# A change to a kernel

A Trainium2 kernel in raw Bass. Each change is traced through the code before it is run; then its result is given, and at the end why.

## The inputs

From the reference program:

~~~python
kernel_name = 'mk_hybrid_d1_jaxref_r4_308dd6'
~~~

The reference program's inputs, by name, type and shape:

~~~text
L0_attn_a_x: float32 [2, 1024, 512]
L0_attn_a_w_qkv: float32 [512, 8192]
L0_attn_a_w_z: float32 [512, 4096]
L0_attn_a_w_b: float32 [512, 32]
L0_attn_a_w_a: float32 [512, 32]
L0_attn_a_conv_w: float32 [4, 8192]
L0_attn_a_dt_bias: float32 [32]
L0_attn_a_A_log: float32 [32]
L0_attn_a_norm_w: float32 [128]
L0_attn_a_w_out: float32 [4096, 512]
L0_attn_b_A_log: float32 [512, 16]
L0_attn_b_x_proj_w: float32 [32, 512]
L0_attn_b_x_proj_b: float32 [32]
L0_attn_b_dt_proj_w: float32 [512, 512]
L0_attn_b_dt_proj_b: float32 [512]
L0_attn_b_out_proj_w: float32 [512, 512]
L0_attn_b_out_proj_b: float32 [512]
L0_ffn_gate_up_packed: int32 [2816, 64]
L0_ffn_gate_up_scales: float16 [4, 2816]
L0_ffn_down_packed: int32 [512, 176]
L0_ffn_down_scales: float16 [11, 512]
~~~

## The kernel

This version passes the check below. Parts that the changes do not touch are left out, as marked.

~~~python
from contextlib import ExitStack
import math
import concourse.bass as bass
from concourse import mybir
F32 = mybir.dt.float32
F16 = mybir.dt.float16
I32 = mybir.dt.int32
ALU = mybir.AluOpType
ACT = mybir.ActivationFunctionType
AX = mybir.AxisListType
P = 128
BANK = 512
B, T, D = 2, 1024, 512
KT = D // P
HK, HV, DK = 16, 32, 128
# ... lines 16 to 21 stand in the diff
NC = T // CHUNK
NH = T // BANK
INNER = 1408
GU = 2 * INNER
OT, IT, HT = GU // P, INNER // P, D // P
# ... lines 27 to 40 stand in the diff
        self.seen = {e: {} for e in ENGINES}
    def counter(self, name):
        return Signal(self.ctx.enter_context(self.nc.semaphore(name)))
    def step(self, engine, issue, after=(), raises=None, by=1):
        waits = []
        for signal, value in [m for m in after if m is not None]:
            if self.seen[engine].get(signal, 0) < value:
                self.seen[engine][signal] = value
                waits.append((signal.sem, value))
        mark = None
# ... lines 51 to 58 stand in the diff
                eng.wait_ge(sem, value)
            made = issue(eng)
            if raises is not None:
                made.then_inc(raises.sem, by)
    def launch(self):
        with self.nc.Block() as block:
            @block.sync
            def _(eng):
                self.play("sync", eng)
            @block.tensor
            def _(eng):
                self.play("tensor", eng)
            @block.vector
            def _(eng):
                self.play("vector", eng)
            @block.scalar
            def _(eng):
                self.play("scalar", eng)
            @block.gpsimd
# ... lines 78 to 94 stand in the diff
        self.s = Schedule(nc, ctx)
# ... lines 96 to 101 stand in the diff
        self.pool_done = self.s.counter("pool_done")
        self.stored = self.s.counter("stored")
        self.loads = {}
    def sb(self, stack, name, shape, dt=F32):
        return stack.enter_context(self.nc.sbuf_tensor(name, shape, dt))
    def take_bank(self):
        i = self.ring[self.ring_at % len(self.ring)]
        self.ring_at += 1
# ... lines 110 to 116 stand in the diff
    def dve(self, issue, after=()):
        return self.s.step("vector", issue, after, self.dve_done)
    def pool(self, issue, after=()):
        return self.s.step("gpsimd", issue, after, self.pool_done)
    def load(self, slot, out, in_, after=()):
        if slot not in self.loads:
            self.loads[slot] = self.s.counter(f"load_{slot}")
        return self.s.step("sync", lambda e: e.dma_start(out, in_), after, self.loads[slot], 16)
    def store(self, out, in_, after=()):
        return self.s.step("sync", lambda e: e.dma_start(out, in_), after, self.stored, 16)
    def matmuls(self, out, pairs, after=()):
        n = len(pairs)
# ... lines 129 to 144 stand in the diff
    def select(ap, pattern, op, base, mult, fill_value, after):
        return m.pool(lambda e: e.affine_select(out=ap, in_=ap, pattern=pattern, compare_op=op,
                                                fill=fill_value, base=base, channel_multiplier=mult), [after])
    k = fill(ident[:, :], 0.0)
    done.append(select(ident[:, :], [[-1, P]], ALU.not_equal, 0, 1, 1.0, k))
# ... lines 150 to 160 stand in the diff
        k = fill(t[:, :], -1.0)
        k = select(v, [[-2 * s, nb], [0, s]], ALU.is_ge, -s, 1, 0.0, k)
        done.append(select(v, [[2 * s, nb], [0, s]], ALU.is_ge, 2 * s - 1, -1, 0.0, k))
        c["neg_mask"][s] = t
    for i, value in enumerate((EPS, LN_EPS, -0.5 * math.log(DK), 1.0)):
        done.append(fill(bias[:, i:i + 1], value))
    c["eps"], c["ln_eps"], c["q_scale"], c["one"] = (bias[:, i:i + 1] for i in range(4))
    c["ready"] = done[-1]
    return c
def layer_norm_T(m, c, x, xn, xnT, stats, after):
    ready = []
# ... lines 172 to 176 left out
        marks.append(m.dve(lambda e, t=t, six=six: e.bn_aggr(moments[:, t, :], six), [k]))
    rstd = stats["rstd"]
    k = m.act(lambda e: e.activation(rstd[:, :], moments[:, :, 1], ACT.Ln, bias=c["ln_eps"]), [marks[-1], c["ready"]])
    k = m.act(lambda e: e.activation(rstd[:, :], rstd[:, :], ACT.Exp, scale=-0.5), [k])
    free = [None, None]
    for t in range(NC):
        scratch = xn[:, t % 2, :]
        k2 = m.dve(lambda e, t=t, o=scratch: e.tensor_scalar(o, x[:, t, :], moments[:, t, 0:1], rstd[:, t:t + 1],
                                                             ALU.subtract, ALU.mult), [k, free[t % 2]])
# ... lines 186 to 191 left out
        done = m.act(lambda e, b=b, t=t: e.copy(xnT[:, :, t * P:(t + 1) * P],
# ... lines 193 to 196 left out
def softplus(m, c, value, tail, after):
    k = m.act(lambda e: e.activation(tail, value, ACT.Abs), after)
    k = m.act(lambda e: e.activation(tail, tail, ACT.Exp, scale=-1.0), [k])
    k = m.act(lambda e: e.activation(tail, tail, ACT.Ln, bias=c["one"]), [k, c["ready"]])
    return m.dve(lambda e: e.scalar_tensor_tensor(value, value, 0.0, tail, ALU.max, ALU.add), [k, *after])
def attention(m, c, dram, x_in, x_out):
    with ExitStack() as st:
        sb = lambda name, shape: m.sb(st, name, shape)
        x = sb("x", [P, NC, D])
        xnT = sb("xnT", [P, KT, T])
        stats = {"six": sb("six", [P, NC, 6]), "moments": sb("moments", [P, NC, 2]), "rstd": sb("rstd", [P, NC])}
        w_ba = sb("w_ba", [P, KT, 2 * HV])
        dt_bias = sb("dt_bias", [P, HV])
        decay_rate = sb("decay_rate", [P, HV])
        gate = sb("gate", [P, NC, 2 * HV])
        gate_tail = sb("gate_tail", [P, NC, 2 * HV])
        gc = sb("gc", [P, HV, NC])
        g_in = sb("g_in", [P, HV, NC])
        gc_beta = sb("gc_beta", [P, HV, NC])
        e_gc = sb("e_gc", [P, HV, NC])
        neg_e_gc = sb("neg_e_gc", [P, HV, NC])
        conv_w = sb("conv_w", [P, TAPS, CONV_DIM // P])
        norm_w = sb("norm_w", [P, 1])
        w_qkv = sb("w_qkv_slots", [P, 2, KT, 4 * P])
        w_z = sb("w_z_unit", [P, KT, REP * P])
        w_out = sb("w_out_unit", [P, REP, D])
        raw = sb("raw", [P, 2, PAD + T])
        conv = sb("conv", [P, 2, T])
        kq = sb("kq", [P, 2, 2, T])
# ... lines 226 to 241 stand in the diff
        u = sb("u", [P, 2, REP, P])
        q_state = sb("q_state", [P, 2, REP, P])
        k_scaled = sb("k_scaled", [P, 2, REP, P])
        xn = o[:, 0, 0:4, :, :].rearrange("p (s a) r w -> p s (a r w)", s=2)
        INV_BANKS, K_BANK, U_BANK, Q_BANK = (2, 3), 4, 5, 6
# ... lines 247 to 249 left out
        lT_i, inv_i, invT_i = inst(lT), inst(inv), inst(invT)
        gc_dram = dram["gc"]
# ... lines 252 to 257 left out
        bank, _ = m.take_bank()
        for i in range(2):
            k2 = m.pe(lambda e, i=i, bank=bank: e.transpose(banks[bank][:, i * P:(i + 1) * P], conv_rows[:, i, :],
                                                            c["ident"][:, :]), [k, c["ready"]], last=i == 1)
        taps_ready = m.act(lambda e, bank=bank: e.copy(conv_w[:, :, :].rearrange("p t n -> p (t n)"),
                                                       banks[bank][:, 0:2 * P]), [k2])
        m.bank_free[bank] = taps_ready
        params = m.load("params", norm_w[:, :], dram["norm_w"].rearrange("(p o) -> p o", o=1))
        rate = m.act(lambda e: e.activation(decay_rate[:, :], decay_rate[:, :], ACT.Exp), [params])
# ... lines 267 to 275 stand in the diff
            _, g = units[n]
            s = n % 2
            src = dram["w_qkv"].rearrange("(k p) c -> p k c", p=P)
# ... lines 279 to 281 left out
        def gates(b, normed):
            bank, bank_free = m.take_bank()
            ps = banks[bank][:, :].rearrange("p (c h) -> p c h", c=NC)
            for t in range(NC):
                k = m.matmuls(ps[:, t, :], [(xnT[:, j, t * P:(t + 1) * P], w_ba[:, j, :]) for j in range(KT)],
                              [*normed, params, bank_free])
            k1 = m.dve(lambda e: e.tensor_scalar(gate[:, :, 0:HV], ps[:, :, 0:HV], -1.0, None, ALU.mult),
                       [k, *free["gates"]])
            k2 = m.dve(lambda e: e.tensor_tensor(gate[:, :, HV:], ps[:, :, HV:],
                                                 dt_bias[:, :].unsqueeze(1).broadcast_to([P, NC, HV]), ALU.add), [k])
            m.bank_free[bank] = k2
            k = softplus(m, c, gate[:, :, :], gate_tail[:, :, :], [k1, k2])
            by_head = lambda ap: ap.rearrange("p c h -> p h c")
            k1 = m.dve(lambda e: e.tensor_tensor(g_in[:, :, :], by_head(gate[:, :, HV:]),
                                                 decay_rate[:, :].unsqueeze(2).broadcast_to([P, HV, NC]), ALU.mult),
                       [k, rate])
            bank, bank_free = m.take_bank()
            ps2 = banks[bank][:, 0:HV * NC]
            k2 = m.matmuls(ps2, [(c["upper"][:, :], g_in[:, :, :].rearrange("p h c -> p (h c)"))],
                           [k1, bank_free, c["ready"]])
            ps3 = ps2.rearrange("p (h c) -> p h c", h=HV)
            k3 = m.dve(lambda e: e.tensor_scalar(gc[:, :, :], ps3, -1.0, None, ALU.mult), [k2])
            m.bank_free[bank] = k3
            k4 = m.dve(lambda e: e.tensor_tensor(gc_beta[:, :, :], gc[:, :, :], by_head(gate[:, :, 0:HV]), ALU.add), [k3])
            k5 = m.act(lambda e: e.activation(e_gc[:, :, :], gc[:, :, :], ACT.Exp), [k3])
            k6 = m.dve(lambda e: e.tensor_scalar(neg_e_gc[:, :, :], e_gc[:, :, :], -1.0, None, ALU.mult), [k5])
            ready["gates", b] = [k4, k5, k6]
            turned = gate_tail[:, :, :].rearrange("p c h -> p (c h)")[:, 0:2 * P].rearrange("p (a w) -> p a w", w=P)
            flat = gc[:, :, :].rearrange("p h c -> p (h c)")
            bank, bank_free = m.take_bank()
            for a in range(2):
                k7 = m.pe(lambda e, a=a, bank=bank: e.transpose(banks[bank][:, a * P:(a + 1) * P],
                                                                flat[:, a * P:(a + 1) * P], c["ident"][:, :]),
                          [k3, bank_free, c["ready"]], last=a == 1)
            k8 = m.act(lambda e, bank=bank: e.copy(turned, banks[bank][:, 0:2 * P].rearrange("p (a w) -> p a w", w=P)),
                       [k7, k])
            m.bank_free[bank] = k8
            dst = gc_dram[b].rearrange("(a h) t -> a h t", a=2)
            for a in range(2):
                ready["gc_dram", b] = m.store(dst[a].rearrange("h (c w) -> (h c) w", w=P), turned[:, a, :], [k8])
        def project(n):
            b, g = units[n]
            s = n % 2
            for part in range(4):
                r = part % 2
                col = (KEY_DIM // P + g, g, 2 * KEY_DIM // P + REP * g, 2 * KEY_DIM // P + REP * g + 1)[part]
                row, acc = raw[:, r, :], conv[:, r, :]
# ... lines 329 to 352 left out
                if part < 2:
                    sq = row[:, PAD:PAD + T]
                    k_sq = m.pool(lambda e, sq=sq, acc=acc: e.tensor_tensor(sq, acc, acc, ALU.mult), [k, taps])
                    for h in range(NH):
                        bank, bank_free = m.take_bank()
                        half = sq[:, h * BANK:(h + 1) * BANK]
                        k2 = m.matmuls(banks[bank][:, :], [(c["ones"][:, :], half)], [k_sq, bank_free, c["ready"]])
                        k2 = m.act(lambda e, half=half, bank=bank: e.activation(half, banks[bank][:, :], ACT.Ln,
                                                                                bias=c["eps"]), [k2])
                        m.bank_free[bank] = k2
                        yield
                    bias = c["q_scale"] if part == 1 else 0.0
# ... lines 365 to 371 left out
                else:
                    free["raw"][r] = taps
                    for q in range(NC // 4):
                        bank, bank_free = m.take_bank()
                        for i in range(4):
                            t = 4 * q + i
                            k2 = m.pe(lambda e, bank=bank, i=i, t=t, acc=acc: e.transpose(
                                banks[bank][:, i * P:(i + 1) * P], acc[:, t * P:(t + 1) * P], c["ident"][:, :]),
                                [k, bank_free], last=i == 3)
                        dst = v_tok[:, s, 4 * q:4 * q + 4, part - 2, :]
                        k3 = m.act(lambda e, dst=dst, bank=bank: e.copy(
                            dst, banks[bank][:, :].rearrange("p (i w) -> p i w", w=P)), [k2, free["v_tok"][s]])
                        m.bank_free[bank] = k3
                        ready["v", n] = k3
                        yield
# ... lines 387 to 397 stand in the diff
                      [k, k1, *ready["gates", b]])
            yield
            k = m.pool(lambda e: e.affine_select(out=decay[:, :, :, :], in_=decay[:, :, :, :],
                                                 pattern=[[0, REP], [0, NC], [1, P]], compare_op=ALU.is_ge,
# ... lines 402 to 408 stand in the diff
            yield
        def within(n):
            s = n % 2
            for t in range(NC):
                cols = slice(t * P, (t + 1) * P)
                bank, bank_free = m.take_bank()
                ps = banks[bank][:, 0:2 * P].rearrange("p (a w) -> p a w", a=2)
                k = m.matmuls(ps, [(kq[:, s, 0, cols], kq[:, s, :, cols])],
                              [ready["k", n], ready["q", n], bank_free])
                for a, dst in ((0, lT), (1, aT)):
                    k2 = m.dve(lambda e, a=a, dst=dst, t=t, ps=ps: e.tensor_tensor(
                        dst[:, t, :, :], ps[:, a, :].unsqueeze(1).broadcast_to([P, REP, P]), decay[:, :, t, :],
                        ALU.mult), [k, ready["decay", n], free["lT"], *free["aT"]])
# ... lines 422 to 428 stand in the diff
                    t = 4 * q + i
                    k = m.pe(lambda e, bank=bank, i=i, t=t: e.transpose(
                        banks[bank][:, i * P:(i + 1) * P], kq[:, s, 0, t * P:(t + 1) * P], c["ident"][:, :]),
                        [bank_free], last=i == 3)
                k = m.act(lambda e, q=q, bank=bank: e.copy(
                    k_tok[:, 4 * q:4 * q + 4, :], banks[bank][:, :].rearrange("p (i w) -> p i w", w=P)),
                    [k, free["k_tok"]])
# ... lines 436 to 456 stand in the diff
                    k2 = m.pe(lambda e, i=i, evens=evens: e.matmul(ps[:, i, :], lt[:, i, :], evens[:, i, :, :],
                                                                  start=True, stop=True),
                              [k, m.bank_free[bank]], last=i == ni - 1)
                    if i % 4 == 3:
                        yield
                mask = c["neg_mask"][s][:, :].unsqueeze(1).broadcast_to([P, ni, P // 2])
                k = m.dve(lambda e, mask=mask: e.tensor_tensor(off[:, half, :, :], ps, mask, ALU.mult),
# ... lines 464 to 475 left out
                if s < 32:
                    k = m.dve(lambda e: e.transpose(ttT.rearrange("p n w -> p (n w)"),
                                                    tt.rearrange("p n w -> p (n w)")), [k])
                else:
                    for q in (0, 64):
                        k = m.dve(lambda e, q=q: e.transpose(ttT[q:q + 32, :, q + 32:q + 64],
                                                             tt[q + 32:q + 64, :, q:q + 32]), [k])
                yield
            h = P // 2
# ... lines 485 to 490 stand in the diff
            for i in range(ni):
                k2 = m.pe(lambda e, i=i: e.matmul(ps[0:h, i, :], off[h:P, half, i, :], ttT[h:P, i, h:P],
                                                  start=True, stop=True), [k], last=i == ni - 1)
            yield
            free["off"][half] = k2
            k = m.act(lambda e: e.copy(ttT[0:h, :, h:P], ps[0:h, :, :]), [k2])
# ... lines 497 to 500 left out
        def scan(n):
            b, g = units[n]
            s = n % 2
            h0 = REP * g
            flat = lambda ap: ap.rearrange("p r w -> p (r w)")
            k_state = [m.dve(lambda e: e.memset(flat(state[:, :, :]), 0.0), [free["state"]])]
            for t in range(NC):
                sl, half = t % 2, t // 4
                cols = slice(t * P, (t + 1) * P)
# ... lines 510 to 513 left out
                k_qs = m.matmuls(flat(qs), [(kq[:, s, 1, cols], flat(state[:, :, :]))],
                                 [m.bank_free[Q_BANK]])
                yield
                for r in range(REP):
                    k_r = m.dve(lambda e, r=r, t=t, sl=sl: e.scalar_tensor_tensor(
                        resid[:, sl, r, :], ks[:, r, :], neg_e_gc[:, h0 + r, t:t + 1], v_tok[:, s, t, r, :],
# ... lines 520 to 526 stand in the diff
                        q_state[:, sl, r, :], qs[:, r, :], ACT.Copy, scale=e_gc[:, h0 + r, t:t + 1]),
                        [k_qs, free["q_state"][sl]])
                m.bank_free[Q_BANK] = k_q
# ... lines 530 to 540 left out
                sps = banks[K_BANK][:, 2 * P:4 * P].rearrange("p (r w) -> p r w", r=REP)
                for r in range(REP):
                    k_s = m.pe(lambda e, r=r, sl=sl: e.matmul(sps[:, r, :], k_scaled[:, sl, r, :], u[:, sl, r, :],
                                                              start=True, stop=True),
                               [k_uc, k_kw, k_r], last=r == REP - 1)
                for r in range(REP):
                    k_a = m.pe(lambda e, r=r, t=t, sl=sl: e.matmul(aps[:, r, :], aT[:, t, r, :], u[:, sl, r, :],
                                                                  start=True, stop=True), [k_uc], last=r == REP - 1)
                free["u"][sl] = k_a
                free["k_scaled"][sl] = k_s
                yield
# ... lines 552 to 573 stand in the diff
            s = n % 2
            k_wz = m.load("w_z", w_z[:, :, :], dram["w_z"].rearrange("(k p) c -> p k c", p=P)[
                :, :, g * REP * P:(g + 1) * REP * P], [free["w_z"]])
# ... lines 577 to 592 stand in the diff
                ps = banks[bank][:, :].rearrange("p (i w) -> p i w", i=2)
                for i in range(2):
                    t = 2 * q + i
# ... lines 596 to 602 stand in the diff
            k = m.dve(lambda e: e.tensor_tensor(o_n, o_n, z[:, :, :, :], ALU.mult), [k, k_o])
            free["z"] = k
            yield
            for t in range(NC):
                sl = t % 2
                bank, bank_free = m.take_bank()
                for r in range(REP):
                    k2 = m.pe(lambda e, bank=bank, r=r, t=t: e.transpose(banks[bank][:, r * P:(r + 1) * P],
                                                                        o_n[:, t, r, :], c["ident"][:, :]),
                              [k, bank_free], last=r == REP - 1)
                k3 = m.act(lambda e, bank=bank, sl=sl: e.activation(
                    oT[:, sl, :, :], banks[bank][:, 0:REP * P].rearrange("p (r w) -> p r w", r=REP), ACT.Copy,
                    scale=norm_w[:, 0:1]), [k2, params, free["oT"][sl]])
# ... lines 616 to 618 left out
                k4 = m.matmuls(banks[bank][:, :], [(oT[:, sl, r, :], w_out[:, r, :]) for r in range(REP)],
                               [k3, k_wo, bank_free])
                free["oT"][sl] = k4
                k5 = m.dve(lambda e, bank=bank, t=t: e.tensor_tensor(x[:, t, :], banks[bank][:, :], x[:, t, :],
                                                                     ALU.add), [k4, ready["x", b]])
                m.bank_free[bank] = k5
                yield
            free["o"][s] = k2
# ... lines 627 to 634 stand in the diff
                for gen in list(live):
                    try:
                        next(gen)
                    except StopIteration:
                        live.remove(gen)
# ... lines 640 to 646 stand in the diff
                                                       [ready["x", b], free["x"], free["xnT"], *free["o"]])][-1:]
# ... lines 648 to 665 stand in the diff
def unpack_weights(m, c, dram, w_gu, w_down):
    with ExitStack() as st:
        sb = lambda name, shape, dt=F32: m.sb(st, name, shape, dt)
        m.ring = list(range(8))
        words_gu = sb("words_gu", [P, OT, D // NIB], I32)
# ... lines 671 to 673 left out
        scale = sb("scale", [P, 2, P])
        wide = IT * P
# ... lines 676 to 678 left out
        top = sb("top", [P, 2, wide])
# ... lines 680 to 685 left out
        for i, n in enumerate((n_gu, n_down)):
            k1 = m.dve(lambda e, i=i, n=n: e.tensor_copy(rows[0:n, i, :], rows16[0:n, i, :]), [k])
# ... lines 688 to 690 left out
            k3 = m.act(lambda e, i=i, n=n, bank=bank: e.copy(scale[:, i, 0:n], m.banks[bank][:, 0:n]), [k2])
# ... lines 692 to 700 left out
        for n, (words, tiles, groups, sc, k_s, dst, at) in enumerate(pieces):
# ... lines 702 to 709 left out
            k1 = m.dve(lambda e, nb=nb, mg=mg: e.tensor_scalar(mg, nb, 7, None, ALU.bitwise_and), [k, slot_free[s]])
            k2 = m.dve(lambda e, vl=vl, mg=mg: e.tensor_scalar(vl, mg, -4.0, 0.0, ALU.add, ALU.max), [k1])
            k3 = m.dve(lambda e, tp=tp, mg=mg: e.tensor_scalar(tp, mg, 7.0, 2.0, ALU.is_ge, ALU.mult), [k1])
            k4 = m.dve(lambda e, vl=vl, mg=mg: e.tensor_tensor(vl, vl, mg, ALU.add), [k2])
            k5 = m.dve(lambda e, vl=vl, tp=tp: e.tensor_tensor(vl, vl, tp, ALU.add), [k3, k4])
            k6 = m.dve(lambda e, tp=tp, nb=nb: e.tensor_scalar(tp, nb, 8.0, 0.5, ALU.is_lt, ALU.subtract), [k5])
# ... lines 716 to 735 left out
def feed_forward(m, c, w_gu, w_down, x_in, x_out, tag):
    with ExitStack() as st:
        sb = lambda name, shape: m.sb(st, f"{name}_{tag}", shape)
# ... lines 739 to 741 left out
        xnT = sb("xnT", [P, KT, T])
        stats = {"six": sb("six", [P, NC, 6]), "moments": sb("moments", [P, NC, 2]), "rstd": sb("rstd", [P, NC])}
        gate = sb("gate", [P, 2, BANK])
        hidden = sb("hidden", [P, 2, IT, BANK])
        squares = sb("squares", [P, D])
# ... lines 747 to 749 left out
        n_gate = n_rms = 0
        for b in range(B):
            k_x = m.load(f"x_{tag}", x[:, :, :], x_in[b].rearrange("(c p) d -> p c d", p=P), [free_x])
            k_n = [k for k in layer_norm_T(m, c, x, xn, xnT, stats, [k_x, free_xnT])][-1]
            for h in range(NH):
                hid = hidden[:, h, :, :]
                cols = slice(h * BANK, (h + 1) * BANK)
                for i in range(IT):
                    ps = []
# ... lines 759 to 766 left out
                    k1 = m.act(lambda e, s=s, bank=ps[0][0]: e.activation(gate[:, s, :], m.banks[bank][:, :], ACT.Silu),
                               [ps[0][1], gate_free[s]])
                    m.bank_free[ps[0][0]] = k1
                    k2 = m.dve(lambda e, s=s, bank=ps[1][0], i=i, hid=hid: e.tensor_tensor(
# ... lines 771 to 773 left out
                for q in range(BANK // P):
# ... lines 775 to 780 left out
                    k3 = m.act(lambda e, s=s, bank=bank: e.activation(squares[:, :], m.banks[bank][:, :], ACT.Square,
# ... lines 782 to 791 left out
        m.s.step("sync", lambda e: e.wait_ge(m.stored.sem, m.stored.count))
        m.s.launch()
def state_space(m, c, dram, x_in, x_out):
    with ExitStack() as st:
        sb = lambda name, shape: m.sb(st, f"{name}_ss", shape)
# ... lines 797 to 799 left out
        xnT = sb("xnT", [P, KT, T])
# ... lines 801 to 839 left out
        k3 = m.act(lambda e, bank=bank: e.copy(bc_wT[:, :, :], m.banks[bank][:, 0:KT * 2 * NS].rearrange(
            "p (j w) -> p j w", j=KT)), [k2])
# ... lines 842 to 860 left out
        for b in range(B):
# ... lines 862 to 886 left out
            for n in range(NS):
# ... lines 888 to 893 left out
                for i in range(KT):
# ... lines 895 to 899 left out
                    k2 = m.pool(lambda e, s=s, i=i, r=r: e.tensor_tensor(drive[:, s, :], dtx[:, i, :], rows[:, r, 0, :],
# ... lines 901 to 932 left out
        m.s.step("sync", lambda e: e.wait_ge(m.stored.sem, m.stored.count))
        m.s.launch()
def program(nc, a, out):
    with ExitStack() as ctx:
# ... lines 937 to 941 left out
        dram["gc"] = nc.dram_tensor("gc_rows", [B, HV, T], F32, kind="Internal").ap()
        dram["bc"] = nc.dram_tensor("bc_rows", [B, 2 * NS, T], F32, kind="Internal").ap()
# ... lines 944 to 969 left out
        value = np.ascontiguousarray(inputs[name])
# ... lines 971 to 977 left out
~~~

## The check

Each version is built for the chip and then run in the instruction-level simulator with its race detector on. The run must end, and the outputs must be finite and agree with the reference within bounds. A version can fail by a data race, a semaphore race, a deadlock, NaN or inf, wrong values, a read of memory that it has not written, or a refusal by the build. The simulator fills memory that was never written with NaN and refuses most reads of bytes that still belong to an earlier tile.

## Change 1, to the kernel above

~~~diff
--- before.py
+++ after.py
@@ -16,6 +16,7 @@
 REP = HV // HK
 KEY_DIM, VALUE_DIM = HK * DK, HV * DK
 CONV_DIM = 2 * KEY_DIM + VALUE_DIM
+BASE = 16
 TAPS = 4
 PAD = TAPS - 1
 CHUNK = P
@@ -27,14 +28,63 @@
 NIB = 8
 NS = 16
 LN_EPS, EPS = 1e-5, 1e-6
+SOLVE_COLUMNS = 8 * 4 * P + 16 * (4 * P + P) + 8 * (4 + 6) * P
+FINISH_COLUMNS = 8 * (4 * 2 * P + 2 * P + 2 * D)
+PROJECT_COLUMNS = 4 * 4 * T + 2 * T + 2 * T
+HOP = 80
+STEP_COLUMNS = 16
 NO_WEIGHT = -1e4
 ENGINES = ("sync", "tensor", "vector", "scalar", "gpsimd")
+def words(ap):
+    return ap.free_size()
+class Prices:
+    def matmul(self, out, lhsT, rhs, **_):
+        passes = 4 if lhsT.dtype == F32 else 1
+        return passes * max(words(rhs), words(lhsT) // 2) / 2.4
+    def stream_shuffle(self, out, *_):
+        return 120 + words(out) / 0.96
+    def transpose(self, out, in_, *ident):
+        return words(in_) / 1.2 if ident else 65 + words(in_) / 0.96
+    def activation(self, out, *_, **__):
+        return 220 + words(out) / 1.2
+    def copy(self, out, *_):
+        return 190 + words(out) / 1.2
+    def mul(self, out, *_):
+        return 190 + words(out) / 1.2
+    def tensor_tensor(self, out, *_):
+        return 65 + words(out) / 0.96
+    def scalar_tensor_tensor(self, out, *_):
+        return 65 + words(out) / 0.96
+    def tensor_tensor_scan(self, out, *_):
+        return 65 + words(out) / 0.96
+    def tensor_scalar(self, out, *_):
+        return 65 + words(out) / 1.9
+    def tensor_copy(self, out, *_):
+        return 65 + words(out) / 0.96
+    def tensor_reduce(self, out, in_, *_, **__):
+        return 65 + words(in_) / 0.96
+    def bn_stats(self, out, in_):
+        return 65 + words(in_) / 0.96
+    def bn_aggr(self, *_):
+        return 80
+    def memset(self, out, *_):
+        return 40 + words(out) / 1.0
+    def affine_select(self, out, **_):
+        return 150 + words(out) / 1.2
+    def dma_start(self, out, in_):
+        return 2500
+    def wait_ge(self, *_):
+        return 0
 class Signal:
     def __init__(self, sem):
         self.sem, self.count = sem, 0
 class Schedule:
     def __init__(self, nc, ctx):
         self.nc, self.ctx = nc, ctx
+        self.prices = Prices()
+        self.clock = {e: 0.0 for e in ENGINES}
+        self.done_at = {}
+        self.latest = 0.0
         self.clear()
     def clear(self):
         self.queue = {e: [] for e in ENGINES}
@@ -51,8 +101,16 @@
         if raises is not None:
             raises.count += by
             mark = (raises, raises.count)
+        start = max([self.clock[engine]] + [self.done_at.get(m, 0.0) + HOP for m in after if m is not None])
+        price = self.prices_of(engine) * issue(self.prices)
+        self.clock[engine] = start + (60 if engine == "sync" else price)
+        self.latest = start + price
+        if mark is not None:
+            self.done_at[mark] = self.latest
         self.queue[engine].append((waits, issue, raises, by))
         return mark
+    def prices_of(self, engine):
+        return 2.3 if engine == "gpsimd" else 1.0
     def play(self, engine, eng):
         for waits, issue, raises, by in self.queue[engine]:
             for sem, value in waits:
@@ -78,17 +136,20 @@
             def _(eng):
                 self.play("gpsimd", eng)
         self.clear()
-def weave(streams):
-    streams = list(streams)
-    while streams:
-        for pair in list(streams):
-            gen, turns = pair
-            for _ in range(turns):
-                try:
-                    next(gen)
-                except StopIteration:
-                    streams.remove(pair)
-                    break
+def weave(m, streams):
+    live = [[gen, share, 0.0, 0.0] for gen, share in streams]
+    while live:
+        now = m.s.clock["tensor"]
+        ready = [a for a in live if a[3] <= now]
+        pick = min(ready, key=lambda a: a[2] / a[1]) if ready else min(live, key=lambda a: a[3])
+        before = m.pe_columns
+        m.s.latest = now
+        try:
+            next(pick[0])
+        except StopIteration:
+            live.remove(pick)
+        pick[2] += m.pe_columns - before + STEP_COLUMNS
+        pick[3] = m.s.latest + HOP
 class Machine:
     def __init__(self, nc, ctx):
         self.nc, self.ctx = nc, ctx
@@ -96,6 +157,7 @@
         self.banks = [ctx.enter_context(nc.psum_tensor(f"bank{i}", [P, BANK], F32)) for i in range(8)]
         self.bank_free = [None] * 8
         self.ring, self.ring_at = list(range(8)), 0
+        self.pe_columns = 0
         self.mm_done = self.s.counter("mm_done")
         self.act_done = self.s.counter("act_done")
         self.dve_done = self.s.counter("dve_done")
@@ -110,7 +172,8 @@
         freed, self.bank_free[i] = self.bank_free[i], (None, i)
         assert freed is None or freed[0] is not None, f"bank {i} is taken twice"
         return i, freed
-    def pe(self, issue, after=(), last=True):
+    def pe(self, issue, after=(), last=True, columns=P):
+        self.pe_columns += columns
         return self.s.step("tensor", issue, after, self.mm_done if last else None)
     def act(self, issue, after=()):
         return self.s.step("scalar", issue, after, self.act_done)
@@ -129,16 +192,21 @@
         mark = None
         for i, (lhsT, rhs) in enumerate(pairs):
             mark = self.pe(lambda e, a=lhsT, r=rhs, i=i: e.matmul(out, a, r, start=i == 0, stop=i == n - 1),
-                           after if i == 0 else (), last=i == n - 1)
+                           after if i == 0 else (), last=i == n - 1, columns=rhs.free_size())
         return mark
 def constants(m, stack):
     c = {}
     c["ident"] = m.sb(stack, "ident", [P, P])
     c["ones"] = m.sb(stack, "ones", [P, P])
     c["upper"] = m.sb(stack, "upper", [P, P])
-    c["neg_super"] = m.sb(stack, "neg_super", [P, P])
+    c["block_mask"] = m.sb(stack, "block_mask", [P, P])
+    c["strict"] = m.sb(stack, "strict", [P, P])
+    c["strict_even"] = m.sb(stack, "strict_even", [P, BASE])
+    c["strict_odd"] = m.sb(stack, "strict_odd", [P, BASE])
+    c["base_ident"] = m.sb(stack, "base_ident", [P, BASE])
     c["bias"] = m.sb(stack, "bias_cols", [P, 4])
-    ident, ones, upper, sup, bias = c["ident"], c["ones"], c["upper"], c["neg_super"], c["bias"]
+    ident, ones, upper, bias = c["ident"], c["ones"], c["upper"], c["bias"]
+    block, strict = c["block_mask"], c["strict"]
     done = []
     def fill(ap, value):
         return m.pool(lambda e: e.memset(ap, value))
@@ -150,11 +218,18 @@
     done.append(fill(ones[:, :], 1.0))
     k = fill(upper[:, :], 1.0)
     done.append(select(upper[:, :], [[1, P]], ALU.is_ge, 0, -1, 0.0, k))
-    k = fill(sup[:, :], 0.0)
-    pairs = sup[:, :].rearrange("p (j e) -> p j e", e=2)
-    done.append(select(pairs[:, :, 1:2], [[-2, P // 2]], ALU.not_equal, 0, 1, -1.0, k))
+    cut = lambda t: t[:, :].rearrange("p (q w) -> p q w", w=BASE)
+    for t, value in ((block, 1.0), (strict, -1.0)):
+        k = fill(t[:, :], value)
+        k = select(cut(t), [[-BASE, P // BASE], [0, BASE]], ALU.is_ge, 0, 1, 0.0, k)
+        k = select(cut(t), [[BASE, P // BASE], [0, BASE]], ALU.is_ge, BASE - 1, -1, 0.0, k)
+    k = select(strict[:, :], [[-1, P]], ALU.is_ge, -1, 1, 0.0, k)
+    for name, t, first, step in (("strict_even", strict, 0, 2), ("strict_odd", strict, 1, 2), ("base_ident", ident, 0, 1)):
+        folded = cut(t)[:, first::step, :].rearrange("p q w -> p w q")
+        done.append(m.dve(lambda e, name=name, folded=folded: e.tensor_reduce(c[name][:, :], folded, AX.X, ALU.add),
+                          [k, *done]))
     c["neg_mask"] = {}
-    for s in (2, 4, 8, 16, 32):
+    for s in (16, 32):
         t = m.sb(stack, f"neg_mask{s}", [P, P // 2])
         nb = P // (2 * s)
         v = t[:, :].rearrange("p (b w) -> p b w", w=s)
@@ -226,16 +301,21 @@
         v_tok = sb("v_tok", [P, 2, NC, REP, P])
         k_tok = sb("k_tok", [P, NC, P])
         decay = sb("decay", [P, REP, NC, P])
-        k_weight = sb("k_weight", [P, NC, REP])
-        chunk_decay = sb("chunk_decay", [P, REP, NC])
+        k_weight = sb("k_weight", [P, 2, NC, REP])
+        chunk_decay = sb("chunk_decay", [P, 2, REP, NC])
         lT = sb("lT", [P, NC, REP, P])
         aT = sb("aT", [P, NC, REP, P])
         inv = sb("inv", [P, NC, REP, P])
         invT = sb("invT", [P, NC, REP, P])
+        l_quads = sb("l_quads", [P, NC * REP, 32])
+        l_base = sb("l_base", [P, 2, NC * REP, BASE])
+        n_base = sb("n_base", [P, NC * REP, BASE])
+        row_base = sb("row_base", [P, NC * REP, BASE])
         off = sb("off", [P, 2, NC, P // 2])
         o = sb("o", [P, 2, NC, REP, P])
         z = sb("z", [P, NC, REP, P])
-        o_rstd = sb("o_rstd", [P, NC, REP])
+        o_rstd = sb("o_rstd", [P, 2, NC, REP])
+        squares = sb("squares", [P, REP, P])
         oT = sb("oT", [P, 2, REP, P])
         state = sb("state", [P, REP, P])
         resid = sb("resid", [P, 2, REP, P])
@@ -267,9 +347,9 @@
         pad_zero = m.pool(lambda e: e.memset(raw[:, :, 0:PAD], 0.0))
         free = {"w_qkv": [None, None], "raw": [None, None], "conv": [None, None], "kq": [None, None],
                 "v_tok": [None, None], "o": [None, None], "w_z": None, "w_out": None, "z": None,
-                "decay": None, "k_tok": None, "lT": None, "aT": [], "oT": [None, None], "x": None, "xnT": None,
+                "decay": [], "k_tok": None, "lT": None, "aT": [], "oT": [None, None], "x": None, "xnT": None,
                 "resid": [None, None], "u": [None, None], "q_state": [None, None], "k_scaled": [None, None],
-                "off": [None, None], "k_weight": None, "gates": [], "o_rstd": None}
+                "off": [None, None], "k_weight": [None, None], "gates": [], "o_rstd": [None, None], "squares": [None, None]}
         ready = {}
         units = [(b, g) for b in range(B) for g in range(HK)]
         def load_unit(n):
@@ -387,11 +467,13 @@
                     free["conv"][r] = k2
         def decays(n):
             b, g = units[n]
+            s = n % 2
             h0 = REP * g
+            assert n - 1 < b * HK or ("within", n - 1) in ready
             k = m.load("decay", decay[:, :, :, :].rearrange("p r c w -> p r (c w)"),
-                       gc_dram[b, h0:h0 + REP, :].partition_broadcast(P), [ready["gc_dram", b], free["decay"]])
-            k1 = m.act(lambda e: e.activation(chunk_decay[:, :, :], decay[:, :, :, P - 1], ACT.Exp),
-                       [k, free["k_weight"]])
+                       gc_dram[b, h0:h0 + REP, :].partition_broadcast(P), [ready["gc_dram", b], *free["decay"]])
+            k1 = m.act(lambda e: e.activation(chunk_decay[:, s, :, :], decay[:, :, :, P - 1], ACT.Exp),
+                       [k, free["k_weight"][s]])
             yield
             col = gc_beta[:, h0:h0 + REP, :].unsqueeze(3).broadcast_to([P, REP, NC, P])
             k = m.dve(lambda e: e.tensor_tensor(decay[:, :, :, :], decay[:, :, :, :], col, ALU.subtract),
@@ -402,7 +484,7 @@
                                                  fill=NO_WEIGHT, base=0, channel_multiplier=-1), [k])
             yield
             k = m.act(lambda e: e.activation(decay[:, :, :, :], decay[:, :, :, :], ACT.Exp), [k])
-            k2 = m.pool(lambda e: e.tensor_copy(k_weight[:, :, :], decay[:, :, :, P - 1].rearrange("p r c -> p c r")),
+            k2 = m.pool(lambda e: e.tensor_copy(k_weight[:, s, :, :], decay[:, :, :, P - 1].rearrange("p r c -> p c r")),
                         [k])
             ready["decay", n] = k
             ready["k_weight", n] = [k1, k2]
@@ -422,7 +504,8 @@
                 m.bank_free[bank] = k2
                 ready["lT", n, t] = k2
                 yield
-            free["decay"] = k2
+            free["decay"] = [k2, *ready["k_weight", n]]
+            ready["within", n] = k2
             for q in range(NC // 4):
                 bank, bank_free = m.take_bank()
                 for i in range(4):
@@ -436,21 +519,55 @@
                 m.bank_free[bank] = k
                 ready["k_tok", n] = k
                 yield
+        def invert_base(n):
+            made = ready["lT", n, NC - 1]
+            for q in range(0, P, 32):
+                k = m.dve(lambda e, q=q: e.transpose(l_quads[q:q + 32, :, :], lT_i[q:q + 32, :, q:q + 32]),
+                          [made, free["l_quads"]])
+                yield
+            wide = lambda t: t[:, :].unsqueeze(1).broadcast_to([P, NC * REP, BASE])
+            even, odd = l_base[:, 0, :, :], l_base[:, 1, :, :]
+            k1 = m.dve(lambda e: e.tensor_tensor(even, l_quads[:, :, 0:BASE], wide(c["strict_even"]), ALU.mult),
+                       [k, c["ready"], free["l_base"]])
+            k2 = m.dve(lambda e: e.tensor_tensor(odd, l_quads[:, :, BASE:2 * BASE], wide(c["strict_odd"]), ALU.mult),
+                       [k])
+            free["l_quads"] = k2
+            yield
+            k = m.dve(lambda e: e.tensor_tensor(n_base[:, :, :], even, odd, ALU.add), [k2, *free["n_base"]])
+            factor = m.dve(lambda e: e.tensor_tensor(even, even, odd, ALU.add), [k])
+            yield
+            for j in range(1, BASE - 1):
+                mask = [16 * (lane // 16) + j for lane in range(32)]
+                row, cols = row_base[:, :, 0:j], n_base[:, :, 0:j]
+                k = m.dve(lambda e, row=row, cols=cols, mask=mask: e.stream_shuffle(row, cols, mask), [k])
+                yield
+                col = even[:, :, j:j + 1].broadcast_to([P, NC * REP, j])
+                k = m.dve(lambda e, row=row, col=col: e.tensor_tensor(row, row, col, ALU.mult), [k, factor])
+                yield
+                k = m.dve(lambda e, row=row, cols=cols: e.tensor_tensor(cols, cols, row, ALU.add), [k])
+                yield
+            k = m.dve(lambda e: e.tensor_tensor(n_base[:, :, :], n_base[:, :, :], wide(c["base_ident"]), ALU.add), [k])
+            free["l_base"] = k
+            ready["base", n] = k
+            yield
         def invert(n, half):
             i0, ni = half * NC, NC
             insts = slice(i0, i0 + ni)
             lt, tt, ttT = lT_i[:, insts, :], inv_i[:, insts, :], invT_i[:, insts, :]
             bank = INV_BANKS[half]
             ps = banks[bank][:, :].rearrange("p (n w) -> p n w", n=ni)
-            made = ready["lT", n, 4 * half + 3]
-            wide = lambda ap: ap.unsqueeze(1).broadcast_to([P, ni, P])
-            k = m.pool(lambda e: e.tensor_tensor(ttT, lt, wide(c["neg_super"][:, :]), ALU.mult),
-                       [made, free["invT", half], c["ready"]])
-            k = m.pool(lambda e: e.tensor_tensor(ttT, ttT, wide(c["ident"][:, :]), ALU.add), [k])
-            yield
-            k = m.dve(lambda e: e.transpose(tt.rearrange("p n w -> p (n w)"), ttT.rearrange("p n w -> p (n w)")), [k])
-            yield
-            for s in (2, 4, 8, 16, 32):
+            blocks = tt.rearrange("p n (q w) -> p n q w", w=BASE)
+            base = n_base[:, insts, :].unsqueeze(2).broadcast_to([P, ni, P // BASE, BASE])
+            keep = c["block_mask"][:, :].rearrange("p (q w) -> p q w", w=BASE).unsqueeze(1).broadcast_to(
+                [P, ni, P // BASE, BASE])
+            k = m.pool(lambda e: e.tensor_tensor(blocks, base, keep, ALU.mult),
+                       [ready["base", n], free["inv", half], c["ready"]])
+            free["n_base"][half] = k
+            yield
+            k = m.dve(lambda e: e.transpose(ttT.rearrange("p n w -> p (n w)"), tt.rearrange("p n w -> p (n w)")),
+                      [k, free["invT", half]])
+            yield
+            for s in (16, 32):
                 nb = P // (2 * s)
                 evens = tt.rearrange("p n (b e w) -> p n b e w", e=2, w=s)[:, :, :, 0, :]
                 for i in range(ni):
@@ -485,6 +602,7 @@
             for i in range(ni):
                 k2 = m.pe(lambda e, i=i: e.matmul(ps[h:P, i, :], lt[0:h, i, h:P], tt[0:h, i, 0:h],
                                                   start=True, stop=True), [k, m.bank_free[bank]], last=i == ni - 1)
+            free["inv", half] = k2
             yield
             k = m.act(lambda e: e.mul(off[h:P, half, :, :], ps[h:P, :, :], -1.0), [k2])
             yield
@@ -520,7 +638,7 @@
                         ALU.mult, ALU.add), [k_ks, ready["v", n], *ready["gates", b], free["resid"][sl]])
                 k_kw = m.pool(lambda e, t=t, sl=sl: e.tensor_tensor(
                     k_scaled[:, sl, :, :], k_tok[:, t, :].unsqueeze(1).broadcast_to([P, REP, P]),
-                    k_weight[:, t, :].unsqueeze(2).broadcast_to([P, REP, P]), ALU.mult),
+                    k_weight[:, s, t, :].unsqueeze(2).broadcast_to([P, REP, P]), ALU.mult),
                     [ready["k_tok", n], *ready["k_weight", n], free["k_scaled"][sl]])
                 for r in range(REP):
                     k_q = m.act(lambda e, r=r, t=t, sl=sl: e.activation(
@@ -552,22 +670,28 @@
                 k_state = []
                 for r in range(REP):
                     k_state.append(m.dve(lambda e, r=r, t=t: e.scalar_tensor_tensor(
-                        state[:, r, :], state[:, r, :], chunk_decay[:, r, t:t + 1], sps[:, r, :], ALU.mult, ALU.add),
+                        state[:, r, :], state[:, r, :], chunk_decay[:, s, r, t:t + 1], sps[:, r, :], ALU.mult, ALU.add),
                         [k_s, k_qs, *ready["k_weight", n]]))
                 m.bank_free[K_BANK] = k_state[-1]
                 k_o = m.dve(lambda e, t=t, sl=sl: e.tensor_tensor(o[:, s, t, :, :], aps, q_state[:, sl, :, :], ALU.add),
                             [k_a, k_q, free["o"][s]])
                 free["q_state"][sl] = k_o
+                for r in range(REP):
+                    k_sq = m.act(lambda e, r=r, t=t: e.activation(
+                        squares[:, r, :], o[:, s, t, r, :], ACT.Square, accum_out=o_rstd[:, s, t, r:r + 1]),
+                        [k_o, free["o_rstd"][s], free["squares"][r]])
+                    free["squares"][r] = k_sq
                 m.bank_free[U_BANK] = k_o
                 yield
             free["state"] = k_o
             free["kq"][s] = k_a
             free["v_tok"][s] = k_r
             free["k_tok"] = k_kw
-            free["k_weight"] = k_o
+            free["k_weight"][s] = k_o
             free["aT"] = [k_a]
             free["invT", 0] = free["invT", 1] = k_a
             ready["o", n] = k_o
+            ready["o_squares", n] = k_sq
             free["gates"] = [k_o, k_q]
         def finish(n):
             b, g = units[n]
@@ -577,16 +701,13 @@
             k_wo = m.load("w_out", w_out[:, :, :], dram["w_out"].rearrange("(h p) n -> p h n", p=P)[
                 :, g * REP:(g + 1) * REP, :], [free["w_out"]])
             o_n = o[:, s, :, :, :]
-            k = m.pool(lambda e: e.tensor_tensor(z[:, :, :, :], o_n, o_n, ALU.mult), [ready["o", n], free["z"]])
-            yield
-            k = m.dve(lambda e: e.tensor_reduce(o_rstd[:, :, :], z[:, :, :, :], AX.X, ALU.add), [k, free["o_rstd"]])
-            k_ss = k
-            k = m.act(lambda e: e.activation(o_rstd[:, :, :], o_rstd[:, :, :], ACT.Ln, bias=c["eps"], scale=1.0 / DK),
-                      [k])
-            k = m.act(lambda e: e.activation(o_rstd[:, :, :], o_rstd[:, :, :], ACT.Exp, scale=-0.5), [k])
-            k_o = m.pool(lambda e: e.tensor_tensor(o_n, o_n, o_rstd[:, :, :].unsqueeze(3).broadcast_to(
-                [P, NC, REP, P]), ALU.mult), [k])
-            free["o_rstd"] = k_o
+            rstd = o_rstd[:, s, :, :]
+            k = m.act(lambda e: e.activation(rstd, rstd, ACT.Ln, bias=c["eps"], scale=1.0 / DK),
+                      [ready["o_squares", n]])
+            k = m.act(lambda e: e.activation(rstd, rstd, ACT.Exp, scale=-0.5), [k])
+            k_o = m.pool(lambda e: e.tensor_tensor(o_n, o_n, rstd.unsqueeze(3).broadcast_to(
+                [P, NC, REP, P]), ALU.mult), [k, ready["o", n]])
+            free["o_rstd"][s] = k_o
             yield
             for q in range(NC // 2):
                 bank, bank_free = m.take_bank()
@@ -596,7 +717,7 @@
                     k = m.matmuls(ps[:, i, :], [(xnT[:, j, t * P:(t + 1) * P], w_z[:, j, :]) for j in range(KT)],
                                   [k_wz, *ready["xnT", b], bank_free])
                 k = m.act(lambda e, q=q, ps=ps: e.activation(
-                    z[:, 2 * q:2 * q + 2, :, :].rearrange("p i r w -> p i (r w)"), ps, ACT.Silu), [k, k_ss])
+                    z[:, 2 * q:2 * q + 2, :, :].rearrange("p i r w -> p i (r w)"), ps, ACT.Silu), [k, free["z"]])
                 m.bank_free[bank] = k
                 yield
             free["w_z"] = free["xnT"] = (m.mm_done, m.mm_done.count)
@@ -627,8 +748,8 @@
             free["w_out"] = k4
             free["x"] = k5
         def solve(n):
-            yield from decays(n)
             yield from within(n)
+            yield from invert_base(n)
             a, b2 = invert(n, 0), invert(n, 1)
             live = [a, b2]
             while live:
@@ -640,7 +761,9 @@
                 yield
             yield from scan(n)
         free["state"] = None
-        free["invT", 0] = free["invT", 1] = None
+        free["invT", 0] = free["invT", 1] = free["inv", 0] = free["inv", 1] = None
+        free["l_quads"] = free["l_base"] = None
+        free["n_base"] = [None, None]
         for b in range(B):
             ready["x", b] = m.load("x", x[:, :, :], x_in[b].rearrange("(c p) d -> p c d", p=P), [free["x"]])
             ready["xnT", b] = [k for k in layer_norm_T(m, c, x, xn, xnT, stats,
@@ -648,18 +771,20 @@
             gates(b, ready["xnT", b])
             first = b * HK
             load_unit(first)
-            def behind(n):
-                if n - 2 >= first:
-                    yield from finish(n - 2)
-                if n < first + HK:
-                    yield from project(n)
+            def made(n):
+                yield from project(n)
+                yield from decays(n)
             for n in range(first, first + HK + 2):
                 if n + 1 < first + HK:
                     load_unit(n + 1)
-                streams = [(behind(n), 1)]
+                streams = []
                 if first <= n - 1 < first + HK:
-                    streams.append((solve(n - 1), 2))
-                weave(streams)
+                    streams.append((solve(n - 1), SOLVE_COLUMNS))
+                if n - 2 >= first:
+                    streams.append((finish(n - 2), FINISH_COLUMNS))
+                if n < first + HK:
+                    streams.append((made(n), PROJECT_COLUMNS))
+                weave(m, streams)
             free["x"] = m.store(x_out[b].rearrange("(c p) d -> p c d", p=P), x[:, :, :], [free["x"]])
         m.s.step("sync", lambda e: e.wait_ge(m.stored.sem, m.stored.count))
         m.s.launch()
~~~

### Trace

1. The diff, in order:
- `BASE = 16`.
- Cost constants, `Prices`, and `clock`, `done_at`, `latest` in `Schedule`. `step` now also calls `issue(self.prices)`.
- `weave(m, streams)` picks streams by modelled time. `pe_columns` is counted in `pe` and `matmuls`.
- Constants: `neg_super` and masks 2, 4, 8 go. `block_mask`, `strict`, `strict_even`, `strict_odd`, `base_ident` come.
- SBUF: `k_weight`, `chunk_decay`, `o_rstd` get two slots. `l_quads`, `l_base`, `n_base`, `row_base`, `squares` are new.
- `free` entries, `decays`, `within`, new `invert_base`, and a changed start of `invert`.
- `scan` writes squares sums; `finish` reads them. `solve` drops `decays`; `made` takes it.

2. Does pricing break on an engine call? Printed calls include `matmul(out, lhsT, rhs, start=, stop=)`, `transpose`, `activation` with keywords, `affine_select(out=...)`, `tensor_reduce(out, in_, AX.X, ALU.add)`, `mul`, `copy`, `memset`, `wait_ge` and `dma_start(out, in_)`. Each has a method of fitting signature returning a number. Only the cost model is called, so nothing is emitted twice. Closed for the printed calls.

3. Constants. `cut(t)` is [128, 8, 16]. The selects keep p >= 16q and p <= 16q+15; then p-w-1 >= 0 leaves strictly lower entries at -1. `strict_even` sums q = 0,2,4,6 over the innermost axis of [P,16,4] into [P,16]. Is `c["ready"]` enough for these DVE results? It is a gpsimd mark. Their readers are DVE instructions waiting on a later `dve_done` value, which covers the reduces by count. `block_mask` is written and read on gpsimd; `program` launches the constants in a Block of their own before `attention`, and `c["ready"]` is `None` by then. Closed.

4. `invert_base` values. `l_quads[q+a, i, b]` becomes L[q+a, q+b]. `even` and `odd` keep each half's diagonal block, so M = -L strictly lower. Trip j=1: the shuffle copies lane 1 or 17 of each quadrant, one column wide, then adds M[:,1]*row. Middle j=7: row 7, columns 0..6, final because k=1..6 were added. Last j=14 serves row 15. Adding `base_ident` gives the block inverse. All columns used were written first.

5. Waits in it. `k2` does not wait for `k1`, but the sum waits on `k2`, whose count includes `k1`. The first multiply waits on `factor`. `row_base` has no free mark; its next shuffle waits on a DVE mark later than every earlier reader. `n_base` waits on both halves' gpsimd readers. Closed.

6. `invert`. `tt` is written by gpsimd after `free["inv", half]`, the PE mark following the last reader `tt[0:h, i, 0:h]`. Earlier DVE readers of `tt` precede that PE read through `k`. `ttT` is rewritten whole after `free["invT", half]` = `k_a`. The 32x32 transpose is right because `tt` is block diagonal. Operands are SBUF, so gpsimd is legal.

7. Moved `decays`. Round n: `solve(n-1)` runs `within(n-1)` first, and `decays(n)` follows all of `project(n)`. Can the assert fire? `project` issues about 20480 columns against 24576 for `solve`, and `within` is the first part of `solve`; shares keep the two near the same fraction, so it should be set. For n=16, b=1, `15 < 16` skips it. The load waits on the last DVE reader plus both copies out of `decay`. `k_weight` slot n%2: its old reader precedes `k_s`, then `k_o`; `k1` waits on `k_o`, and the gpsimd copy follows `k1` through the subtract. Closed.

8. Slots across streams. `scan(n-1)` uses slot (n-1)%2 of `o` and `o_rstd`, while `finish(n-2)` uses n%2. `finish(n-3)` ended in the previous round, as `weave` drains all streams. The square reads `o` after `k_o`; `finish` rewrites `o` after Ln and Exp, which follow `ready["o_squares", n]`. `z` now waits on `free["z"]`. Printed ring banks are freed before their stream yields; some `project` lines are left out.

9. Space in `attention`, bytes per partition. `x` and `xnT` 32768, stats 288, `w_ba` 1024, `dt_bias` and `decay_rate` 256, `gate` and `gate_tail` 4096, five `gc` arrays 5120, `conv_w` and `norm_w` 1028: 44580. `w_qkv` 16384, `w_z` and `w_out` 8192, `raw` 8216, `conv` 8192: 85564. `kq` and `v_tok` 32768, `k_tok` 4096, `decay` 8192, `k_weight` and `chunk_decay` 256: 130876. `lT`, `aT`, `inv`, `invT` 32768: 163644.

10. New base buffers: 2048 + 2048 + 1024 + 1024 = 6144, giving 169788. `off` 4096, `o` 16384, `z` 8192, `o_rstd` 128, `squares` 1024: 199612. `oT` 2048, `state` 1024, `resid`, `u`, `q_state`, `k_scaled` 8192: 210876.

11. Constants live at the same time: five [P,P] tiles 2560, three folded 192, two masks 512, `bias` 16: 3280. Total 214156. The Trainium skill's "SBUF — State Buffer" page gives 224 KiB active less 16 KiB of descriptor scratch, which is 212992. The total is 1164 over, before any unprinted buffer.

12. Is that total consistent with the passing version? It lacks 6144 + 1024 + 192 of the attention buffers, and its constants were 2048 + 1280 + 16 = 3344. That gives 206860, which fits with 6132 to spare. The growth of 7296 crosses the line. No printed stack closes early: the tiles of `attention` all enter `st`. Whether unseen setup shrinks the scratch is not shown.

13. Weighing: ordering, arithmetic and slots close. The riskiest new access otherwise is the gpsimd write of `tt`, closed by `free["inv", half] = k2`. The SBUF total exceeds the stated usable size and would be met when the attention tiles are allocated, before anything runs. The forecast is a build refusal for space, with doubt about the exact reserve.

Verdict before the run: the build refuses it (chance of passing: 38 in 100).

### Result

The version was refused by the build.

~~~text
AssertionError: ran out of SBUF while allocating tensor k_scaled (dt.float32[128, 2, 2, 128]); need 2048B, have 672B (base=228672, top=229344)
  line 1070, in program: attention(m, c, dram, a["x"], x1)
  line 324, in attention: k_scaled = sb("k_scaled", [P, 2, REP, P])
  line 279, in <lambda>: sb = lambda name, shape: m.sb(st, name, shape)
  line 168, in sb: return stack.enter_context(self.nc.sbuf_tensor(name, shape, dt))
~~~

## Trying a fix

Steps 11 to 13 found this fault: the summed SBUF tiles pass the usable size. The message confirms it at `k_scaled`, which needs 2048B with 672B left between base=228672 and top=229344, so 1376 are missing. A repair must free that much; `l_quads` can lie in `off` and `row_base` in the dead odd half of `l_base`.

~~~diff
--- before.py
+++ after.py
@@ -308,9 +308,8 @@
         inv = sb("inv", [P, NC, REP, P])
         invT = sb("invT", [P, NC, REP, P])
-        l_quads = sb("l_quads", [P, NC * REP, 32])
         l_base = sb("l_base", [P, 2, NC * REP, BASE])
         n_base = sb("n_base", [P, NC * REP, BASE])
-        row_base = sb("row_base", [P, NC * REP, BASE])
         off = sb("off", [P, 2, NC, P // 2])
+        l_quads = off[:, 0, :, :].rearrange("p n (a w) -> p (n a) w", w=32)
         o = sb("o", [P, 2, NC, REP, P])
         z = sb("z", [P, NC, REP, P])
@@ -524,5 +523,5 @@
             for q in range(0, P, 32):
                 k = m.dve(lambda e, q=q: e.transpose(l_quads[q:q + 32, :, :], lT_i[q:q + 32, :, q:q + 32]),
-                          [made, free["l_quads"]])
+                          [made, free["l_quads"], free["off"][0]])
                 yield
             wide = lambda t: t[:, :].unsqueeze(1).broadcast_to([P, NC * REP, BASE])
@@ -539,6 +538,6 @@
             for j in range(1, BASE - 1):
                 mask = [16 * (lane // 16) + j for lane in range(32)]
-                row, cols = row_base[:, :, 0:j], n_base[:, :, 0:j]
-                k = m.dve(lambda e, row=row, cols=cols, mask=mask: e.stream_shuffle(row, cols, mask), [k])
+                row, cols = odd[:, :, 0:j], n_base[:, :, 0:j]
+                k = m.dve(lambda e, row=row, cols=cols, mask=mask: e.stream_shuffle(row, cols, mask), [k, factor])
                 yield
                 col = even[:, :, j:j + 1].broadcast_to([P, NC * REP, j])
~~~

The patch frees 2048 and 1024 bytes, so `k_scaled` fits with 1696 left for any later tile. The wait on `free["off"][0]` orders the quadrant copies after the previous unit's last matmul on `off`, and `invert` writes `off` only after `ready["base", n]`. The shuffle now waits on `factor`, the last reader of the odd half. A left-out reader of `off`, or a fault in the new schedule hidden until now, remains the main risk. Chance of passing: 77 in 100.

The patched version passed the check.

The run confirms that `k_scaled` and all later tiles fit, and that the shared bytes are ordered for the check; the patched version was not run on a chip. The patch cures the fault for the check. It gives up the separate room of `l_quads` and `row_base`. The wait on `free["off"][0]` repeats an order that `made` already carries, since the copies into `lT` wait on `free["aT"]`, a later TensorE mark. The wait on `factor` adds an order only at the first shuffle, because every later shuffle follows a multiply that waited on it. Neither wait was tested alone. Sharing `squares` with `q_state` would free 1024 B, too little by itself.

## Why change 1 failed

The build allocates SBUF tile by tile, and a tile must fit below the top; the rule comes from the message, the sizes from the code. Before the change nothing but unused room protected these lines: the tiles of `attention` and the constants stayed below the top. The new base buffers, `squares` and the second slots used up that room.

On a chip. The build refuses this version, so no program exists and nothing reaches a chip.

The trace in hindsight. Steps 9 to 12 decided it; recounted, 214156 B against 212992 B, 1164 over, and growth of 7296 B hold. The message's shortfall is larger by 212 B: 32 B below the top, and 180 B that the printed tiles do not explain, likely padding or unprinted tiles. Step 7 left the assert to a guess ("it should be set"); the patched version keeps `weave`, the shares and the assert, and it builds, so the guess holds. Step 8 left the ring banks of the unseen `project` lines open; the patched version leaves them as they were and passes. The doubt in steps 12 and 13 about the reserve is narrowed by the base: 16564 B below `k_scaled` are not printed tiles, which fits a reserve of 16 KiB.

To carry over. When a change adds tiles or second slots to a kernel whose SBUF is nearly full, add every live tile in bytes per partition, constants included, and compare with 224 KiB less the 16 KiB scratch, allowing for a few hundred bytes the listing does not show.
